# A change to a kernel

A Trainium2 kernel in Tile for eight cores. Each change is traced through the code before it is run; then its result is given, and at the end why.

## The inputs

From the reference program:

~~~python
kernel_name = 'mk_recurrent_d1_jaxref_r8_78caa7'
~~~

The reference program's inputs, by name, type and shape, before any split over the cores:

~~~text
L0_attn_hidden_states: bfloat16 [2, 1024, 512]
L0_attn_in_proj_w: bfloat16 [10304, 512]
L0_attn_conv_weight: bfloat16 [6144, 4]
L0_attn_conv_bias: bfloat16 [6144]
L0_attn_dt_bias: bfloat16 [64]
L0_attn_A_log: bfloat16 [64]
L0_attn_D: bfloat16 [64]
L0_attn_norm_weight: bfloat16 [4096]
L0_attn_out_proj_w: bfloat16 [512, 4096]
L0_ffn_lora_A: bfloat16 [8, 16, 512]
L0_ffn_lora_B: bfloat16 [8, 512, 16]
L0_ffn_W: bfloat16 [512, 512]
L0_ffn_bias: bfloat16 [512]
L0_ffn_lora_weights: bfloat16 [8]
~~~

## The kernel

This version passes the check below.

~~~python
from contextlib import ExitStack
import concourse.bass as bass
from concourse import mybir
from concourse.kernels.custom_comms.mesh import (
    tile_mesh_allgather_device,
    tile_mesh_reducescatter_device,
)
dt = mybir.dt
ALU = mybir.AluOpType
AF = mybir.ActivationFunctionType
BF = dt.bfloat16
F32 = dt.float32
ALL = ("core_a", "core_b", "hbm")
RG = [list(range(8))]
B, L, DM = 2, 1024, 512
NBLK, CPB, Q = 4, 4, 128
LOG_FLOOR = -87.0
NEG = -30000.0
def input_shard_spec():
    return {
        "L0_attn_dt_bias": (ALL,),
        "L0_attn_A_log": (ALL,),
        "L0_attn_D": (ALL,),
        "L0_attn_norm_weight": (ALL,),
        "L0_attn_out_proj_w": (None, ALL),
        "L0_ffn_lora_B": (None, ALL, None),
        "L0_ffn_W": (ALL, None),
        "L0_ffn_bias": (ALL,),
    }
def kernel(tc, ins, outs):
    nc = tc.nc
    V, S, G, T = nc.vector, nc.scalar, nc.gpsimd, nc.tensor
    X = ins["L0_attn_hidden_states"]
    W = ins["L0_attn_in_proj_w"]
    CW, CB_ = ins["L0_attn_conv_weight"], ins["L0_attn_conv_bias"]
    out = outs[0]
    pid = nc.partition_id()
    ET = mybir.EngineType
    with ExitStack() as es:
        cp = es.enter_context(tc.sbuf_pool(name="const", bufs=1))
        wp = es.enter_context(tc.sbuf_pool(name="work", bufs=2))
        kp = es.enter_context(tc.sbuf_pool(name="chunk", bufs=3))
        pmm = es.enter_context(tc.psum_pool(name="pmm", bufs=4))
        psm = es.enter_context(tc.psum_pool(name="psm", bufs=1))
        py = es.enter_context(tc.psum_pool(name="py", bufs=1))
        pos = es.enter_context(tc.psum_pool(name="pos", bufs=1))
        pto = es.enter_context(tc.psum_pool(name="pto", bufs=1))
        xs = [cp.tile([128, CPB, DM], BF, name=f"xs{n}") for n in range(NBLK)]
        xT = [cp.tile([128, CPB * 4, Q], BF, name=f"xT{n}") for n in range(NBLK)]
        wT = {nm: cp.tile([128, 4, r], BF, name=f"wT{nm}") for nm, r in (("c", 128), ("b", 128), ("x", 512), ("z", 512))}
        hb = cp.tile([128, 6, 2, 3 + L], BF, name="hb")
        Gt = cp.tile([128, 16, 128], BF, name="Gt")
        R = cp.tile([128, 8, CPB, 128], BF, name="R")
        ones = cp.tile([128, 128], BF, name="ones")
        mh = cp.tile([128, 4], F32, name="mh")
        ident = cp.tile([128, 128], BF, name="ident")
        triu = cp.tile([128, 128], BF, name="triu")
        tril = cp.tile([128, 128], BF, name="tril")
        diag = cp.tile([128, 4, 3, 128], BF, name="diag")
        gm = cp.tile([128, 63], BF, name="gm")
        wdf = cp.tile([128, 4, 72], BF, name="wdf")
        Aneg = cp.tile([128, 8], F32, name="Aneg")
        woT = cp.tile([128, 4, DM], BF, name="woT")
        xcol = cp.tile([128, 16, 64], BF, name="xcol")
        Sst = [cp.tile([128, 512], BF, name=f"Sst{i}") for i in range(2)]
        blk = [dict() for _ in range(NBLK)]
        ck = [dict() for _ in range(16)]
        def load_x(n, c0, c1, eng):
            b, hf = divmod(n, 2)
            eng.dma_start(out=xs[n][:, c0:c1],
                          in_=X[b, hf * 512 + c0 * 128:hf * 512 + c1 * 128, :].rearrange("(c p) d -> p c d", p=128))
        def load_wT(nm, off, rows):
            nc.sync.dma_start_transpose(wT[nm][:], W[bass.ds(pid * rows + off, rows), :])
        def small(name, shape, src, eng):
            t = cp.tile(shape, BF, name=name)
            eng.dma_start(out=t[:], in_=src)
            return t
        bc128 = lambda k, w: ins[k][:].unsqueeze(0).broadcast_to([128, w])
        def pool_diag():
            for bk in range(4):
                G.tensor_tensor(out=diag[:, bk], in0=ident[:].unsqueeze(1).broadcast_to([128, 3, 128]),
                                in1=cwx[:, bk, 1:4].unsqueeze(2).broadcast_to([128, 3, 128]), op=ALU.mult)
        def pool_mask():
            G.affine_select(out=gm[:], in_=ones[:, 0:63], compare_op=ALU.is_ge, fill=0.0, base=-2,
                            pattern=[[-2, 63]], channel_multiplier=1)
            for cmp, fill, base, pat, cm in (
                    (ALU.is_ge, 0.0, 0, [[0, 8], [1, 128]], -2),
                    (ALU.is_ge, 0.0, 1, [[0, 8], [-1, 128]], 2),
                    (ALU.not_equal, 1.0, -64, [[-1, 8], [0, 128]], 1),
                    (ALU.not_equal, 1.0, -72, [[-1, 8], [0, 128]], 1)):
                G.affine_select(out=R[:, :, 0, :], in_=R[:, :, 0, :], compare_op=cmp, fill=fill, base=base, pattern=pat, channel_multiplier=cm)
        def prep_small_weights():
            lbT = cp.tile([128, 64], BF, name="lbT")
            pl = psm.tile([128, 512], BF, name="psm")
            T.transpose(pl[:, 0:64], lbs[:].rearrange("o n r -> o (n r)"), ident[0:64, 0:64])
            S.copy(out=lbT[:], in_=pl[:, 0:64])
            pw = pmm.tile([128, 512], F32, name="pmm")
            pwv = pw[:, 0:288].rearrange("p (k o) -> p k o", k=4)
            for k in range(4):
                ks = slice(k * 128, (k + 1) * 128)
                T.matmul(pwv[:, k, 8:72], lhsT=wf_n[:, ks], rhs=ident[0:64, 0:64], start=True, stop=False)
                T.matmul(pwv[:, k, 8:72], lhsT=la_n[:, ks], rhs=lbT[:], start=False, stop=True)
                T.matmul(pwv[:, k, 0:8], lhsT=wdt_n[:, ks], rhs=ident[0:8, 0:8], start=True, stop=True)
            S.copy(out=wdf[:], in_=pwv)
        def ln_stats(n, cs):
            w = len(cs)
            st = wp.tile([128, w, 6], F32, name=f"st{w}")
            mv = wp.tile([128, w, 2], F32, name=f"mv{w}")
            rs = wp.tile([128, w], F32, name=f"rs{w}")
            for i, c in enumerate(cs):
                V.bn_stats(out=st[:, i], in_=xs[n][:, c])
                V.bn_aggr(out=mv[:, i], in_=st[:, i])
            V.tensor_scalar(out=rs[:], in0=mv[:, :, 1], scalar1=1e-5, scalar2=None, op0=ALU.add)
            G.tensor_tensor(out=rs[:], in0=rs[:], in1=mh[:, 0:w], op=ALU.pow)
            return n, cs, mv, rs
        def ln_apply(n, cs, mv, rs):
            for i, c in enumerate(cs):
                V.tensor_scalar(out=xs[n][:, c], in0=xs[n][:, c], scalar1=mv[:, i, 0:1], scalar2=rs[:, i:i + 1],
                                op0=ALU.subtract, op1=ALU.mult)
            c0, c1 = cs[0], cs[-1] + 1
            nc.sync.dma_start_transpose(xT[n][:, c0 * 4:c1 * 4], xs[n][:, c0:c1].rearrange("p c d -> p (c d)"))
        def xTk(n, k):
            return xT[n][:].rearrange("p (c k) t -> p c k t", k=4)[:, :, k, :]
        def dtffn(n):
            d = blk[n]
            d["v"] = cp.tile([128, CPB, 8], F32, name=f"dtv{n}")
            d["fpre"] = cp.tile([128, CPB, 64], F32, name=f"fpre{n}")
            p = psm.tile([128, 512], F32, name="psm")
            pv = p[:, 0:288].rearrange("p (c o) -> p c o", c=CPB)
            for c in range(CPB):
                for k in range(4):
                    T.matmul(pv[:, c, :], lhsT=xT[n][:, c * 4 + k, :], rhs=wdf[:, k, :], start=(k == 0), stop=(k == 3))
            V.tensor_tensor(out=d["v"][:], in0=pv[:, :, 0:8],
                            in1=dtb[:].unsqueeze(1).broadcast_to([128, CPB, 8]), op=ALU.add)
            V.tensor_tensor(out=d["fpre"][:], in0=pv[:, :, 8:72],
                            in1=fb[:].unsqueeze(1).broadcast_to([128, CPB, 64]), op=ALU.add)
        def nle():
            S.preload_act_table_set("natural_log_exp_and_others")
        def D_neg(n):
            d = blk[n]
            d["na"] = na = cp.tile([128, CPB, 8], F32, name=f"dtna{n}")
            V.scalar_tensor_tensor(out=na[:], in0=d["v"][:], scalar=-1.0, in1=d["v"][:], op0=ALU.mult, op1=ALU.min)
        def D_chain(n):
            d = blk[n]
            mk = lambda nm, t=F32: cp.tile([128, CPB, 8], t, name=f"{nm}{n}")
            v, na = d["v"], d["na"]
            S.activation(out=na[:], in_=na[:], func=AF.Exp)
            S.activation(out=na[:], in_=na[:], func=AF.Ln, bias=1.0)
            d["dt"] = dtp = mk("dtp")
            V.scalar_tensor_tensor(out=dtp[:], in0=v[:], scalar=0.0, in1=na[:], op0=ALU.max, op1=ALU.add)
            da = mk("da")
            V.tensor_tensor(out=da[:], in0=dtp[:], in1=Aneg[:].unsqueeze(1).broadcast_to([128, CPB, 8]), op=ALU.mult)
            V.tensor_scalar(out=da[:], in0=da[:], scalar1=LOG_FLOOR, scalar2=None, op0=ALU.max)
            d["dah"] = dah = cp.tile([128, 2, CPB, 8], BF, name=f"dah{n}")
            V.tensor_copy(out=dah[:, 0], in_=da[:])
            V.tensor_tensor(out=dah[:, 1], in0=da[:], in1=dah[:, 0], op=ALU.subtract)
            d["ldt"] = ldt = mk("ldt")
            V.tensor_scalar(out=ldt[:], in0=dtp[:], scalar1=1e-18, scalar2=None, op0=ALU.max)
        def D_ldt(n):
            S.activation(out=blk[n]["ldt"][:], in_=blk[n]["ldt"][:], func=AF.Ln)
        def D_cums(n):
            d = blk[n]
            p = psm.tile([128, 512], F32, name="psm")
            dah = d["dah"]
            W8 = CPB * 8
            for i, m in enumerate((triu, tril, ones)):
                for j in range(2):
                    T.matmul(p[:, i * W8:(i + 1) * W8], lhsT=m[:], rhs=dah[:, j].rearrange("p c h -> p (c h)"),
                             start=(j == 0), stop=(j == 1))
            cv = p[:, 0:W8].rearrange("p (c h) -> p c h", c=CPB)
            gs = Gt[:, n * CPB:(n + 1) * CPB]
            q = d["ldt"]
            V.scalar_tensor_tensor(out=q[:], in0=cv, scalar=-1.0, in1=q[:], op0=ALU.mult, op1=ALU.add)
            V.tensor_scalar(out=gs[:, :, 96:104], in0=cv, scalar1=-1.0, scalar2=None, op0=ALU.mult)
            V.scalar_tensor_tensor(out=gs[:, :, 104:112], in0=cv, scalar=-1.0, in1=gs[:, :, 96:104],
                                   op0=ALU.mult, op1=ALU.subtract)
            V.tensor_copy(out=gs[:, :, 64:72], in_=q[:])
            V.tensor_tensor(out=gs[:, :, 72:80], in0=q[:], in1=gs[:, :, 64:72], op=ALU.subtract)
            d["ewd"] = ewd = cp.tile([128, 3, CPB, 8], F32, name=f"ewd{n}")
            S.activation(out=ewd[:].rearrange("p a c h -> p (a c h)"), in_=p[:, 0:3 * W8], func=AF.Exp)
            d["wdt"] = wdt = cp.tile([128, CPB, 8], BF, name=f"wdt{n}")
            V.tensor_tensor(out=wdt[:], in0=ewd[:, 1], in1=d["dt"][:], op=ALU.mult)
            d["dec"] = dec = cp.tile([128, CPB, 8], BF, name=f"dec{n}")
            V.tensor_copy(out=dec[:], in_=ewd[:, 2])
        def segT(n):
            d = blk[n]
            p = psm.tile([128, CPB, 128], BF, name="psm")
            for c in range(CPB):
                T.transpose(p[:, c, :], Gt[:, n * CPB + c, :], ident[:])
            d["ls"] = ls = wp.tile([128, CPB, 128], BF, name="ls")
            V.tensor_copy(out=ls[:], in_=p[:])
            for i in range(2):
                nc.sync.dma_start(out=R[80 + i:81 + i], in_=ls[96 + 8 * i:104 + 8 * i])
            d["Lm"] = wp.tile([128, CPB, 8, 128], BF, name="Lm")
        def seg(n, q):
            d = blk[n]
            c, i = divmod(q, 2)
            p = pmm.tile([128, 512], F32, name="pmm")
            T.matmul(p[:].rearrange("p (h t) -> p h t", h=4), lhsT=d["ls"][0:82, c, :], rhs=R[0:82, i * 4:(i + 1) * 4, c, :],
                     start=True, stop=True)
            S.activation(out=d["Lm"][:, c, i * 4:(i + 1) * 4, :].rearrange("p h t -> p (h t)"), in_=p[:], func=AF.Exp)
        def inproj(n, i, eng=None):
            b, base = n // 2, (n % 2) * 512
            nm, col = ("x", i) if i < 4 else (("b", 0) if i == 4 else ("c", 0))
            p = pmm.tile([128, 512], F32, name="pmm")
            for k in range(4):
                T.matmul(p[:].rearrange("p (c t) -> p c t", c=CPB), lhsT=wT[nm][:, k, col * 128:(col + 1) * 128],
                         rhs=xTk(n, k), start=(k == 0), stop=(k == 3))
            o = hb[:, i, b, 3 + base:3 + base + 512]
            if eng is V:
                V.tensor_copy(out=o, in_=p[:])
            else:
                S.copy(out=o, in_=p[:])
        def tap0(n, bk):
            b, base = n // 2, (n % 2) * 512
            if "h0" not in blk[n]:
                blk[n]["h0"] = wp.tile([128, 4, 512], BF, name="h0")
            V.tensor_scalar(out=blk[n]["h0"][:, bk], in0=hb[:, bk, b, base:base + 512], scalar1=cwx[:, bk, 0:1],
                            scalar2=cbx[:, bk:bk + 1], op0=ALU.mult, op1=ALU.add)
        def convbc(n, i):
            b, base = n // 2, (n % 2) * 512
            w, bias = (cwB, cbB) if i == 4 else (cwC, cbC)
            blk[n][f"cv{i}"] = a = wp.tile([128, 512], F32, name=f"cacc{i}")
            for k in range(4):
                src = hb[:, i, b, base + k:base + k + 512]
                if k == 0:
                    V.tensor_scalar(out=a[:], in0=src, scalar1=w[:, 0:1], scalar2=bias[:], op0=ALU.mult, op1=ALU.add)
                else:
                    V.scalar_tensor_tensor(out=a[:], in0=src, scalar=w[:, k:k + 1], in1=a[:], op0=ALU.mult, op1=ALU.add)
        def silubc(n):
            d = blk[n]
            for i, nm in ((4, "Bch"), (5, "Cch")):
                d[nm] = t = wp.tile([128, CPB, 128], BF, name=nm)
                S.activation(out=t[:].rearrange("p c t -> p (c t)"), in_=d[f"cv{i}"][:], func=AF.Silu)
            d["g"] = g = wp.tile([128, CPB, 64], BF, name="g")
            S.activation(out=g[:], in_=d["fpre"][:], func=AF.Silu)
        def btok(n):
            d = blk[n]
            p = psm.tile([128, CPB, 128], BF, name="psm")
            for c in range(CPB):
                T.transpose(p[:, c, :], d["Bch"][:, c, :], ident[:])
            d["Btok"] = t = wp.tile([128, CPB, 128], BF, name="Btok")
            V.tensor_copy(out=t[:], in_=p[:])
        ph = lambda ap: ap.rearrange("s (p h) -> s p h", h=8)
        bc = lambda ap: ap.unsqueeze(1).broadcast_to([128, 64, 8])
        def convx(i):
            n, c = divmod(i, CPB)
            b, base = n // 2, (n % 2) * 512
            p = pmm.tile([128, 512], F32, name="pmm")
            pv = p[:].rearrange("s (p h) -> s h p", h=8)
            o = base + c * 128
            for bk in range(4):
                for k in range(4):
                    lt = blk[n]["h0"][:, bk, c * 128:(c + 1) * 128] if k == 0 else hb[:, bk, b, o + k:o + k + 128]
                    T.matmul(pv[:, 2 * bk:2 * bk + 2, :], lhsT=lt, rhs=ident[:] if k == 0 else diag[:, bk, k - 1, :],
                             start=(k == 0), stop=(k == 3))
            ck[i]["x"] = x = kp.tile([128, 512], BF, name="xc")
            S.activation(out=x[:], in_=p[:], func=AF.Silu)
        def zproj(i):
            n, c = divmod(i, CPB)
            p = pmm.tile([128, 512], F32, name="pmm")
            for k in range(4):
                T.matmul(p[:], lhsT=xT[n][:, c * 4 + k, :], rhs=wT["z"][:, k, :], start=(k == 0), stop=(k == 3))
            ck[i]["sz"] = sz = kp.tile([128, 512], BF, name="sz")
            S.activation(out=sz[:], in_=p[:], func=AF.Silu)
        def xD(i):
            e = ck[i]
            e["xD"] = y = kp.tile([128, 512], BF, name="xD")
            G.tensor_tensor(out=ph(y[:]), in0=ph(e["x"][:]), in1=bc(Db[:]), op=ALU.mult)
        def xw(i):
            n, c = divmod(i, CPB)
            if n % 2 == 1 and c == CPB - 1:
                return
            e = ck[i]
            e["xw"] = y = kp.tile([128, 512], BF, name="xw")
            G.tensor_tensor(out=ph(y[:]), in0=ph(e["x"][:]), in1=bc(blk[n]["wdt"][:, c, :]), op=ALU.mult)
        def cb(i):
            n, c = divmod(i, CPB)
            d, e = blk[n], ck[i]
            p = psm.tile([128, 512], F32, name="psm")
            T.matmul(p[:, 0:128], lhsT=d["Bch"][:, c, :], rhs=d["Cch"][:, c, :], start=True, stop=True)
            cbm = kp.tile([128, 128], BF, name="cbm")
            V.tensor_tensor(out=cbm[:], in0=p[:, 0:128], in1=triu[:], op=ALU.mult)
            M = d["Lm"][:, c]
            V.tensor_tensor(out=M, in0=M, in1=cbm[:].unsqueeze(1).broadcast_to([128, 8, 128]), op=ALU.mult)
        def yoff(i):
            n, c = divmod(i, CPB)
            e = ck[i]
            if n % 2 == 0 and c == 0:
                e["t2"] = e["xD"]
                return
            p = pos.tile([128, 512], F32, name="pos")
            T.matmul(p[:], lhsT=blk[n]["Cch"][:, c, :], rhs=Sst[n // 2][:], start=True, stop=True)
            t1 = kp.tile([128, 512], BF, name="t1")
            V.tensor_tensor(out=ph(t1[:]), in0=ph(p[:]), in1=bc(blk[n]["ewd"][:, 0, c, :]), op=ALU.mult)
            e["t2"] = t = kp.tile([128, 512], BF, name="t2")
            (V if i == 15 else G).tensor_tensor(out=t[:], in0=t1[:], in1=e["xD"][:], op=ALU.add)
        def state(i):
            n, c = divmod(i, CPB)
            e = ck[i]
            St = Sst[n // 2]
            if n % 2 == 1 and c == CPB - 1:
                return
            p = pos.tile([128, 512], F32, name="pos")
            T.matmul(p[:], lhsT=blk[n]["Btok"][:, c, :], rhs=e["xw"][:], start=True, stop=True)
            if n % 2 == 0 and c == 0:
                V.tensor_copy(out=St[:], in_=p[:])
            else:
                sd = kp.tile([128, 512], BF, name="sd")
                V.tensor_tensor(out=ph(sd[:]), in0=ph(St[:]), in1=bc(blk[n]["dec"][:, c, :]), op=ALU.mult)
                V.tensor_tensor(out=St[:], in0=p[:], in1=sd[:], op=ALU.add)
        def ydiag(i):
            n, c = divmod(i, CPB)
            e = ck[i]
            p = py.tile([128, 512], F32, name="py")
            pv = ph(p[:])
            xv = ph(e["x"][:])
            for h in range(8):
                T.matmul(pv[:, :, h], lhsT=blk[n]["Lm"][:, c, h, :], rhs=xv[:, :, h], start=True, stop=True)
            e["y"] = y = kp.tile([128, 512], BF, name="y")
            V.tensor_tensor(out=y[:].rearrange("s (h p) -> s p h", h=8), in0=pv, in1=ph(e["t2"][:]), op=ALU.add)
            e["yz"] = yz = kp.tile([128, 512], BF, name="yz")
            V.tensor_tensor(out=yz[:], in0=y[:], in1=e["sz"][:], op=ALU.mult)
        def ynorm(i):
            e = ck[i]
            sq = cp.tile([128, 512], BF, name="sq")
            ss = kp.tile([128, 1], F32, name="ss")
            S.activation(out=sq[:], in_=e["y"][:], func=AF.Square, accum_out=ss[:])
            V.tensor_scalar(out=ss[:], in0=ss[:], scalar1=1.0 / 512, scalar2=1e-5, op0=ALU.mult, op1=ALU.add)
            e["rr"] = rr = kp.tile([128, 1], F32, name="rr")
            G.tensor_tensor(out=rr[:], in0=ss[:], in1=mh[:, 0:1], op=ALU.pow)
        def yT(i):
            e = ck[i]
            p = pto.tile([128, 4, 128], BF, name="pto")
            for k in range(4):
                T.transpose(p[:, k, :], e["yz"][:, k * 128:(k + 1) * 128], ident[:])
            e["yT"] = t = kp.tile([128, 4, 128], BF, name="yT")
            V.tensor_copy(out=t[:], in_=p[:])
        def outp(i):
            e = ck[i]
            p = pto.tile([128, 512], F32, name="pto")
            for k in range(4):
                T.matmul(p[:], lhsT=e["yT"][:, k, :], rhs=woT[:, k, :], start=(k == 0), stop=(k == 3))
            j, o = piece_of[i]
            if o == 0:
                po_t[j] = wp.tile([128, len(pieces[j]), DM], BF, name="po")
            S.activation(out=po_t[j][:, o, :], in_=p[:], func=AF.Copy, scale=e["rr"][:])
        pieces = [range(0, 4), range(4, 8), range(8, 12), range(12, 15), range(15, 16)]
        piece_of = {}
        for j, r in enumerate(pieces):
            for i in r:
                piece_of[i] = (j, i - r[0])
        po_t = {}
        xch = {}
        def rscat(j):
            r = pieces[j]
            xch[j] = s = cp.tile([128, len(r), 64], BF, name=f"rsout{j}")
            tile_mesh_reducescatter_device(tc, s[:], po_t[j][:], "R p c (S f) -> S p c f", sizes={"S": 8}, replica_groups=RG)
        def gather(j):
            r = pieces[j]
            w = len(r)
            n, c0 = divmod(r[0], CPB)
            o = cp.tile([128, w, 64], BF, name=f"o{j}")
            V.tensor_tensor(out=o[:], in0=xch[j][:], in1=blk[n]["g"][:, c0:c0 + w], op=ALU.mult)
            V.tensor_tensor(out=o[:], in0=o[:], in1=xcol[:, r[0]:r[0] + w, :], op=ALU.add)
            f = wp.tile([128, w, 8, 64], BF, name="f")
            tile_mesh_allgather_device(tc, f[:], o[:], "R p c f -> S p c R f", replica_groups=RG)
            b, t0 = n // 2, (n % 2) * 512 + c0 * 128
            nc.sync.dma_start(out=out[b, t0:t0 + w * 128, :].rearrange("(c p) d -> p c d", p=128),
                              in_=f[:].rearrange("p c r f -> p c (r f)"))
        start = tc.manual_schedule(engines={ET.PE, ET.Activation, ET.Pool, ET.SP, ET.DVE})
        start.__enter__()
        load_x(0, 0, 2, nc.sync)
        load_x(0, 2, 4, nc.scalar)
        load_wT("c", 9216, 128)
        load_wT("b", 8192, 128)
        load_wT("x", 4096, 512)
        lb_n = small("lb_n", [64, 8, 16], ins["L0_ffn_lora_B"][:, :, :].rearrange("n o r -> o n r"), S)
        lw_b = small("lw_b", [64, 8], ins["L0_ffn_lora_weights"][:].unsqueeze(0).broadcast_to([64, 8]), S)
        wf_n = small("wf_n", [64, DM], ins["L0_ffn_W"][:, :], S)
        la_n = small("la_n", [128, DM], ins["L0_ffn_lora_A"][:, :, :].rearrange("n r d -> (n r) d"), S)
        wdt_n = small("wdt_n", [8, DM], W[bass.ds(pid * 8 + 10240, 8), :], S)
        load_x(1, 0, 4, nc.scalar)
        dtb = small("dtb", [128, 8], bc128("L0_attn_dt_bias", 8), S)
        alog = small("alog", [128, 8], bc128("L0_attn_A_log", 8), S)
        fb = small("fb", [128, 64], bc128("L0_ffn_bias", 64), S)
        cwC = small("cwC", [128, 4], CW[bass.ds(pid * 128 + 5120, 128), :], G)
        cbC = small("cbC", [128, 1], CB_[bass.ds(pid * 128 + 5120, 128)].unsqueeze(1), G)
        cwB = small("cwB", [128, 4], CW[bass.ds(pid * 128 + 4096, 128), :], G)
        V.memset(ones[:], 1.0)
        V.memset(mh[:], -0.5)
        V.memset(hb[:, :, :, 0:3], 0.0)
        V.memset(R[:, :, 0, :], NEG)
        V.memset(Gt[:].rearrange("p c k -> p (c k)").bitcast(dt.uint32), 0)
        V.memset(Gt[:, :, 80:82], -1.0)
        G.affine_select(out=ident[:], in_=ones[:], compare_op=ALU.is_equal, fill=0.0, base=0,
                        pattern=[[-1, 128]], channel_multiplier=1)
        cbB = small("cbB", [128, 1], CB_[bass.ds(pid * 128 + 4096, 128)].unsqueeze(1), G)
        cwx = small("cwx", [128, 4, 4], CW[bass.ds(pid * 512, 512), :].rearrange("(b p) k -> p b k", p=128), G)
        a = ln_stats(0, (0, 1))
        b_ = ln_stats(0, (2, 3))
        ln_apply(*a)
        ln_apply(*b_)
        load_wT("z", 0, 512)
        lbs = cp.tile([64, 8, 16], BF, name="lbs")
        V.scalar_tensor_tensor(out=lbs[:], in0=lb_n[:], scalar=2.0,
                               in1=lw_b[:].unsqueeze(2).broadcast_to([64, 8, 16]), op0=ALU.mult, op1=ALU.mult)
        G.affine_select(out=triu[:], in_=ones[:], compare_op=ALU.is_ge, fill=0.0, base=0,
                        pattern=[[1, 128]], channel_multiplier=-1)
        G.affine_select(out=tril[:], in_=ones[:], compare_op=ALU.is_gt, fill=0.0, base=0,
                        pattern=[[-1, 128]], channel_multiplier=1)
        pool_mask()
        l1 = ln_stats(1, (0, 1, 2, 3))
        nle()
        V.tensor_scalar(out=Aneg[:], in0=alog[:], scalar1=80.0, scalar2=None, op0=ALU.min)
        prep_small_weights()
        S.activation(out=Aneg[:], in_=Aneg[:], func=AF.Exp)
        inproj(0, 5)
        V.tensor_copy(out=Gt[:, :, 0:63], in_=gm[:].unsqueeze(1).broadcast_to([128, 16, 63]))
        V.tensor_scalar(out=Aneg[:], in0=Aneg[:], scalar1=-1.0, scalar2=None, op0=ALU.mult)
        dtffn(0)
        D_neg(0)
        inproj(0, 4)
        ln_apply(*l1)
        load_x(2, 0, 4, nc.sync)
        load_x(3, 0, 4, nc.sync)
        D_chain(0)
        inproj(0, 0)
        D_ldt(0)
        cbx = small("cbx", [128, 4], CB_[bass.ds(pid * 512, 512)].rearrange("(b p) -> p b", p=128), G)
        convbc(0, 5)
        inproj(0, 1)
        D_cums(0)
        for c in range(1, CPB):
            V.tensor_copy(out=R[:, :, c, :], in_=R[:, :, 0, :])
        inproj(0, 2)
        segT(0)
        nc.sync.dma_start_transpose(woT[:], ins["L0_attn_out_proj_w"][:, :])
        inproj(0, 3)
        pool_diag()
        dtffn(1)
        D_neg(1)
        convbc(0, 4)
        Db = small("Db", [128, 8], bc128("L0_attn_D", 8), nc.sync)
        nw = small("nw", [128, 4], ins["L0_attn_norm_weight"][:].rearrange("(b p) -> p b", p=128), nc.sync)
        for b in range(2):
            nc.sync.dma_start(out=xcol[:, b * 8:(b + 1) * 8, :],
                              in_=X[b, :, bass.ds(pid * 64, 64)].rearrange("(c p) o -> p c o", p=128))
        inproj(1, 5)
        D_chain(1)
        inproj(1, 4)
        D_ldt(1)
        seg(0, 0)
        seg(0, 1)
        for bk in range(4):
            tap0(0, bk)
        seg(0, 2)
        D_cums(1)
        inproj(1, 0)
        seg(0, 3)
        seg(0, 4)
        inproj(1, 1)
        seg(0, 5)
        seg(0, 6)
        seg(0, 7)
        silubc(0)
        l2 = ln_stats(2, (0, 1, 2, 3))
        start.__exit__(None, None, None)
        es.enter_context(tc.manual_schedule(engines={ET.PE, ET.Activation, ET.Pool, ET.SP}))
        fill = {0: [(1, 2)], 1: [(1, 3)], 2: [(2, 5)], 3: [(2, 4), (2, 0)],
                4: [(2, 1)], 5: [(2, 2)], 6: [(2, 3)], 7: [(3, 5), (3, 4)],
                8: [(3, 0)], 9: [(3, 1)], 10: [(3, 2)], 11: [(3, 3)]}
        for s in range(18):
            n, c = divmod(s, CPB)
            i, j, k = s, s - 1, s - 2
            A = i < 16
            Bc = 0 <= j < 16
            Cc = 0 <= k < 16
            nx = n + 1 if A and n + 1 < NBLK else None
            nd = n + 2 if A and n + 2 < NBLK else None
            fl = fill.get(s, [])
            ex = nx is not None and c == 3
            if A:
                convx(i)
                if c == 0:
                    btok(n)
                cb(i)
                xD(i)
            if ex:
                zproj(i)
                silubc(nx)
                nle()
                sg = [(lambda q=q: seg(nx, q)) for q in range(8)]
            else:
                sg = []
            pop = lambda m: [sg.pop(0)() for _ in range(min(m, len(sg)))]
            pop(2)
            if Bc:
                yoff(j)
                pop(1)
                ydiag(j)
            if A:
                xw(i)
            if ex and nd:
                D_neg(nd)
                D_chain(nd)
            pop(1)
            if Bc:
                state(j)
            if Cc:
                yT(k)
            for q in fl[:1]:
                inproj(*q, eng=V if ex else None)
            if A and not ex:
                zproj(i)
            pop(1)
            if ex and nd:
                D_ldt(nd)
            if Cc:
                outp(k)
            pop(1)
            if Bc:
                ynorm(j)
            if ex and nd:
                D_cums(nd)
            pop(1)
            for q in fl[1:]:
                inproj(*q, eng=V if ex else None)
            pop(1)
            if nx:
                if c == 1:
                    convbc(nx, 5)
                if c == 2:
                    segT(nx)
                    convbc(nx, 4)
                if c == 3:
                    for bk in range(4):
                        tap0(nx, bk)
            if nd and c == 2:
                dtffn(nd)
            if s == 0:
                ln_apply(*l2)
                for q in range(4):
                    V.tensor_scalar(out=woT[:, q, :], in0=woT[:, q, :], scalar1=nw[:, q:q + 1], scalar2=None, op0=ALU.mult)
                l3 = ln_stats(3, (0, 1, 2, 3))
            if s == 1:
                ln_apply(*l3)
            if Cc:
                for jj, r in enumerate(pieces):
                    if jj < 4:
                        if k == r[-1]:
                            rscat(jj)
                        if k == r[-1] + 1:
                            gather(jj)
        rscat(4)
        gather(4)
~~~

## The check

Each version is built for the chip and then run in the instruction-level simulator with its race detector on. The run must end, and the outputs must be finite and agree with the reference within bounds. A version can fail by a data race, a semaphore race, a deadlock, NaN or inf, wrong values, a read of memory that it has not written, or a refusal by the build. The simulator fills memory that was never written with NaN and refuses most reads of bytes that still belong to an earlier tile. Tile gives a tile its slot at its first write; tiles of one tag take their slots in the order in which the code first writes them, while other ready work may be reordered; a deadlock over slots is found when the kernel is built. The race detector takes semaphore waits and drains, with what follows from them, as order. Queue order serves between TensorE's matmuls and transposes, except in the row-tile case below; on another engine it does not order a compute instruction's write after an earlier compute instruction's read, whatever the distance. It also counts as data races, when nothing orders them, two engines on one PSUM bank and 32-partition quadrant, reads included; two matmuls from different row tiles of one tiling mode into one bank and quadrant; and two Pool instructions in which different Q7 cores both read or both write the same 16 partitions, the cores being counted from each operand's start partition. A wait on an engine's compute instruction covers its earlier compute instructions. Most reads of SBUF or PSUM bytes last written under another tensor's name are refused, padding included.

## Change 1, to the kernel above

~~~diff
--- before.py
+++ after.py
@@ -217,11 +217,13 @@
                 blk[n]["h0"] = wp.tile([128, 4, 512], BF, name="h0")
             V.tensor_scalar(out=blk[n]["h0"][:, bk], in0=hb[:, bk, b, base:base + 512], scalar1=cwx[:, bk, 0:1],
                             scalar2=cbx[:, bk:bk + 1], op0=ALU.mult, op1=ALU.add)
-        def convbc(n, i):
+        def convbc(n, i, ks=range(4)):
             b, base = n // 2, (n % 2) * 512
             w, bias = (cwB, cbB) if i == 4 else (cwC, cbC)
-            blk[n][f"cv{i}"] = a = wp.tile([128, 512], F32, name=f"cacc{i}")
-            for k in range(4):
+            if 0 in ks:
+                blk[n][f"cv{i}"] = wp.tile([128, 512], F32, name=f"cacc{i}")
+            a = blk[n][f"cv{i}"]
+            for k in ks:
                 src = hb[:, i, b, base + k:base + k + 512]
                 if k == 0:
                     V.tensor_scalar(out=a[:], in0=src, scalar1=w[:, 0:1], scalar2=bias[:], op0=ALU.mult, op1=ALU.add)
@@ -293,8 +295,14 @@
             T.matmul(p[:], lhsT=blk[n]["Cch"][:, c, :], rhs=Sst[n // 2][:], start=True, stop=True)
             t1 = kp.tile([128, 512], BF, name="t1")
             V.tensor_tensor(out=ph(t1[:]), in0=ph(p[:]), in1=bc(blk[n]["ewd"][:, 0, c, :]), op=ALU.mult)
+            if not (n % 2 == 1 and c == CPB - 1):
+                e["sd"] = sd = kp.tile([128, 512], BF, name="sd")
             e["t2"] = t = kp.tile([128, 512], BF, name="t2")
             (V if i == 15 else G).tensor_tensor(out=t[:], in0=t1[:], in1=e["xD"][:], op=ALU.add)
+        def sdec(i):
+            n, c = divmod(i, CPB)
+            if "sd" in ck[i]:
+                V.tensor_tensor(out=ph(ck[i]["sd"][:]), in0=ph(Sst[n // 2][:]), in1=bc(blk[n]["dec"][:, c, :]), op=ALU.mult)
         def state(i):
             n, c = divmod(i, CPB)
             e = ck[i]
@@ -306,9 +314,7 @@
             if n % 2 == 0 and c == 0:
                 V.tensor_copy(out=St[:], in_=p[:])
             else:
-                sd = kp.tile([128, 512], BF, name="sd")
-                V.tensor_tensor(out=ph(sd[:]), in0=ph(St[:]), in1=bc(blk[n]["dec"][:, c, :]), op=ALU.mult)
-                V.tensor_tensor(out=St[:], in0=p[:], in1=sd[:], op=ALU.add)
+                V.tensor_tensor(out=St[:], in0=p[:], in1=e["sd"][:], op=ALU.add)
         def ydiag(i):
             n, c = divmod(i, CPB)
             e = ck[i]
@@ -317,6 +323,10 @@
             xv = ph(e["x"][:])
             for h in range(8):
                 T.matmul(pv[:, :, h], lhsT=blk[n]["Lm"][:, c, h, :], rhs=xv[:, :, h], start=True, stop=True)
+            e["p"] = pv
+        def ysum(i):
+            e = ck[i]
+            pv = e["p"]
             e["y"] = y = kp.tile([128, 512], BF, name="y")
             V.tensor_tensor(out=y[:].rearrange("s (h p) -> s p h", h=8), in0=pv, in1=ph(e["t2"][:]), op=ALU.add)
             e["yz"] = yz = kp.tile([128, 512], BF, name="yz")
@@ -470,6 +480,7 @@
         fill = {0: [(1, 2)], 1: [(1, 3)], 2: [(2, 5)], 3: [(2, 4), (2, 0)],
                 4: [(2, 1)], 5: [(2, 2)], 6: [(2, 3)], 7: [(3, 5), (3, 4)],
                 8: [(3, 0)], 9: [(3, 1)], 10: [(3, 2)], 11: [(3, 3)]}
+        bcw = ([(5, (0, 1, 2))], [(5, (3,)), (4, (0, 1))], [(4, (2, 3))], [])
         for s in range(18):
             n, c = divmod(s, CPB)
             i, j, k = s, s - 1, s - 2
@@ -480,62 +491,57 @@
             nd = n + 2 if A and n + 2 < NBLK else None
             fl = fill.get(s, [])
             ex = nx is not None and c == 3
+            sg = [(lambda q=q: seg(nx, q)) for q in range(8)] if ex else []
+            pop = lambda m: [sg.pop(0)() for _ in range(min(m, len(sg)))]
+            if Bc:
+                yoff(j)
+                ydiag(j)
             if A:
-                convx(i)
                 if c == 0:
                     btok(n)
                 cb(i)
+                convx(i)
+                xw(i)
                 xD(i)
+            if Bc:
+                sdec(j)
+                ysum(j)
+                state(j)
             if ex:
                 zproj(i)
-                silubc(nx)
                 nle()
-                sg = [(lambda q=q: seg(nx, q)) for q in range(8)]
-            else:
-                sg = []
-            pop = lambda m: [sg.pop(0)() for _ in range(min(m, len(sg)))]
-            pop(2)
-            if Bc:
-                yoff(j)
-                pop(1)
-                ydiag(j)
-            if A:
-                xw(i)
+            if Cc:
+                yT(k)
+            if nx:
+                for q in bcw[c]:
+                    convbc(nx, *q)
+                if c in (1, 2, 3):
+                    for bk in ((0,), (1,), (2, 3))[c - 1]:
+                        tap0(nx, bk)
             if ex and nd:
                 D_neg(nd)
                 D_chain(nd)
-            pop(1)
-            if Bc:
-                state(j)
-            if Cc:
-                yT(k)
-            for q in fl[:1]:
-                inproj(*q, eng=V if ex else None)
             if A and not ex:
                 zproj(i)
+            if Cc:
+                outp(k)
+            if Bc:
+                ynorm(j)
             pop(1)
             if ex and nd:
                 D_ldt(nd)
-            if Cc:
-                outp(k)
-            pop(1)
-            if Bc:
-                ynorm(j)
+            for q in fl[:1]:
+                inproj(*q, eng=V if ex else None)
+            pop(2)
             if ex and nd:
                 D_cums(nd)
-            pop(1)
+            pop(2)
             for q in fl[1:]:
                 inproj(*q, eng=V if ex else None)
-            pop(1)
-            if nx:
-                if c == 1:
-                    convbc(nx, 5)
-                if c == 2:
-                    segT(nx)
-                    convbc(nx, 4)
-                if c == 3:
-                    for bk in range(4):
-                        tap0(nx, bk)
+            pop(8)
+            if nx and c == 2:
+                segT(nx)
+                silubc(nx)
             if nd and c == 2:
                 dtffn(nd)
             if s == 0:
~~~

### Trace

1. Hunks in order.
 - `convbc` takes `ks`; it makes tag `cacc{i}` (work pool, 2 slots) only when 0 is in `ks`.
 - `yoff` names tile `sd` (chunk pool, 3 slots); new `sdec` writes it; `state` only reads it.
 - `ydiag` is split: the matmuls into `py` (1 bank) stay, and `ysum` holds the two VectorE ops.
 - New table `bcw`; `fill` is a context line and is unaltered.
 - The loop body is reordered: `yoff`/`ydiag` come first, then `btok`, `cb`, `convx`, `xw`, `xD`, `sdec`, `ysum`, `state`. `convbc` and `tap0` move ahead of `inproj(*q, ...)`, `silubc(nx)` moves from c=3 to the end of c=2, and the `pop` counts change.

2. Does every seg still run? At `ex` the pops are 1, 2, 2 and 8 against 8 entries, so all eight run before the step ends. `Lm` is therefore whole before `cb(4(n+1))`. `segT(nx)`, which makes `ls` and `Lm`, ran one step earlier at c=2.

3. `sd`. For j=0 and j=8, `yoff` returns early with no `sd`, and `state` takes its `tensor_copy` branch. For j=7 and j=15 no `sd` is made and `state` returns. For j=1, `sdec(1)` writes `sd` from `Sst[0]`, which `state(0)` wrote a step before, and `state(1)` reads `sd` under the same name. The first write precedes the read for every j, and `sdec` comes before the `St` overwrite in code order.

4. `py` and `pos`, one slot each. In step s TensorE issues `yoff(j)` into pos, `ydiag(j)` into py, then `cb`, `convx`, and `state(j)` into pos. The second pos use waits for the `t1` read on VectorE, which needs only the `yoff` matmul and `ewd`. `ydiag(j+1)` waits for `ysum(j)`, which needs `t2` from Pool (`t1` and `xD(j)`, both already available). No cycle appears. `state(j)` reads `xw(j)`, which Pool issued in step j.

5. `convbc` parts. For nx=1: s=0 does i=5 taps 0 to 2, s=1 does tap 3 and i=4 taps 0 and 1, s=2 does taps 2 and 3; `inproj(1,5)` and `inproj(1,4)` are in the start section. For nx=2 the first part is at s=4, while `fill` has `2: [(2, 5)]` and `3: [(2, 4), (2, 0)]`. For nx=3 the first part is at s=8, with `7: [(3, 5), (3, 4)]`. All sources are written earlier, and the accumulators are complete when `silubc(nx)` reads them at the end of c=2.

6. `silubc(nx)` now precedes `gather` in its step. At s=6 it writes `g(2)`, which takes the slot of `g(0)`; the last reader of `g(0)` is `gather(0)`, at k=4, also s=6 but later in the code. Does this cycle? The reader is a VectorE op, and DVE is absent from the second `manual_schedule(engines={ET.PE, ET.Activation, ET.Pool, ET.SP})`. Its inputs are `rsout0` from `rscat(0)`, issued at s=5, and `g(0)`; neither needs the ScalarE write of `g(2)`. The same holds at s=10 for `g(3)` and `gather(1)`. The body of the reduce-scatter is not printed, but its call lies a step before. On the printed lines there is a wait but no circle. `fpre(nx)` comes from `dtffn(nx)` one block earlier, or from the start section for nx=1.

7. `Bch` and `Cch` at s=4n+2 take the slots of block n-1. Their last readers are `cb(4n-1)`, the block's `btok` and state matmuls, and `yoff(4n-1)` at s=4n; all are earlier in the code. The early write takes no live slot.

8. `tap0` now runs bk 0 at c=1, bk 1 at c=2, bk 2 and 3 at c=3, and before `inproj(*q, ...)` of the same step. Is each `hb` source written by then?
 - nx=1: bk 0 at s=1 and bk 1 at s=2 (both `inproj` in the start section); bk 2 and 3 at s=3, with `inproj(1,2)` at s=0 and `inproj(1,3)` at s=1. Written.
 - nx=2: bk 0 at s=5 (`inproj` at s=3), bk 1 at s=6 (s=4), bk 2 and 3 at s=7 (s=5 and s=6). Written.
 - nx=3: bk 0 at s=9 (s=8), bk 1 at s=10 (s=9), bk 2 at s=11 (s=10), bk 3 at s=11, but `11: [(3, 3)]` is in the same step.

9. Step s=11 by hand: n=2, c=3, nx=3, `ex` true, nd None. The `if nx:` block calls `tap0(3, 2)` and `tap0(3, 3)`. Only further down does `for q in fl[:1]: inproj(*q, eng=V if ex else None)` call `inproj(3, 3)`. Before the change, `tap0` stood after both `fill` loops.

10. Bytes. For n=3, b=1 and base=512. `tap0(3,3)` reads `hb[:, 3, 1, 512:1024]`. `inproj(3,3)` writes `hb[:, 3, 1, 515:1027]`. `inproj(2,3)` wrote columns 3 to 514, and the memset covers only `hb[:, :, :, 0:3]`. Columns 515 to 1023 have no writer before the read. `hb` is a const tile with a single slot, so no other write fills them.

11. Can VectorE's free scheduling save the order? The read is traced first, so the `inproj` copy becomes a write after that read and must wait for it. The Tile dependency fixes the wrong order on every schedule. The read bytes then go into `h0[:, 3]`, and `convx(12)` to `convx(15)` take them as `lhsT` for k=0, so the damage would reach block 3's outputs.

12. Remaining places. Moving `xw` before `xD` on Pool swaps two readers of `xc`; both write separate tiles. PSUM stays at 4+1+1+1+1 = 8 banks, and SBUF gains no tag. `cb` before `convx` uses psm, which `btok` frees through a VectorE copy.

13. Weighing. No build refusal, slot cycle or race was found. The certain fault is the `tap0(3,3)` read of 509 unwritten columns per partition at s=11. Those bytes hold the simulator's NaN fill. By cause this is a read of never-written memory. The forecast is a failure at that read.

Verdict before the run: it reads memory that it has not written, or goes out of bounds (chance of passing: 3 in 100).

### Result

The version read memory that it had not written, or went out of bounds.

~~~text
concourse.bass_interp.WorkerFailure: Worker process crashed during simulation: 1 (exit code 1), 2 (exit code 1), 3 (exit code 1), 4 (exit code 1), 5 (exit code 1), 6 (exit code 1), 7 (exit code 1), 8 (exit code 1)
Worker 1 raised RuntimeError: Attempt to read data for sbuf tensor hb_137 (id: 18) accessed memory that's partially uninitialized
(The other workers' errors are in this exception's `raised`, and on stderr.)
~~~

## Trying a fix

Steps 8 to 11 found it: the tensor hb_137 in the message is `hb`, which `tap0(3, 3)` reads at s=11 before `inproj(3, 3)` writes it. The moved `tap0` block is the line at fault; it must follow `inproj(*q, ...)` of `fl[:1]`.

~~~diff
--- before.py
+++ after.py
@@ -516,7 +516,4 @@
                 for q in bcw[c]:
                     convbc(nx, *q)
-                if c in (1, 2, 3):
-                    for bk in ((0,), (1,), (2, 3))[c - 1]:
-                        tap0(nx, bk)
             if ex and nd:
                 D_neg(nd)
@@ -533,4 +530,7 @@
             for q in fl[:1]:
                 inproj(*q, eng=V if ex else None)
+            if nx and c in (1, 2, 3):
+                for bk in ((0,), (1,), (2, 3))[c - 1]:
+                    tap0(nx, bk)
             pop(2)
             if ex and nd:
~~~

Every `tap0` call now follows the `inproj` that fills its source, the one at s=11 included, and the split over c=1 to 3 stays. No tile, slot or bank is added, and `convx(12)` still comes a step later. What remains open is a second fault: `silubc(nx)` takes the slot of an older `g` before `gather` in the code, and the collective's body is not printed. On the printed lines that wait closes no circle. Chance of passing: 84 in 100.

The patched version passed the check.

The pass confirms that the patched order gives every `tap0` a written source and that the moved `silubc` closes no slot circle; it was not run on a chip. The slot circle was not open before this run, as the try has it: a deadlock over slots is found when the kernel is built, and change 1 had been built and failed only in simulation, with the same order of `silubc` and `gather`. The patch cures the fault, but moves the block for every `nx`, giving up that early place. "it must follow" is too wide: only `tap0(3, 3)` had its writer in the same step. By the code, putting `(3, 3)` beside `(3, 2)` in `fill` at 10 would also serve; that is not run.

## Why change 1 failed

Tile takes dependencies from the accesses as the code traces them: a read traced before a write makes the write wait, so freedom on VectorE cannot restore a producer that comes later in the code. Before the change, `tap0` stood after both `fill` loops, which protected block 3.

A chip would be harmed: `h0[:, 3]` would take stale SBUF bytes, and `convx(12)` to `convx(15)` feed them to the outputs.

The trace in hindsight. The forecast was right. Steps 8 to 11 decided it and hold: the table of sources against `fill`, the write in the same step, the column count and the effect of dependency tracking. The first version was built, which already settles the doubts in steps 4, 6 and 7 about a deadlock over the `py`, `pos`, `g`, `Bch` and `Cch` slots. Its run stopped at that read, so the absence of races and wrong values in the rest of the run is shown only by the patched version, which keeps those moves and passed. Step 6 rested partly on the unprinted body of the reduce-scatter. Step 7 has a false detail: the state matmuls read `Btok`, not `Bch` or `Cch`, so they are not among the readers of those slots. Its conclusion stands, since `cb`, `btok` and `yoff` are the true readers and all come earlier.

To carry over. When a consumer is moved ahead of a filler table's producer inside a software-pipelined loop, list for each block and column the step that writes it, the last block above all, since its slack may be zero steps where other blocks have one or more.
